# A change to a kernel

A Trainium2 kernel in raw Bass. Each change is traced through the code before it is run; then its result is given, and at the end why.

## The inputs

From the reference program:

~~~python
kernel_name = 'mk_cond_resid_d4_seqx_r4_b1aca9'
~~~

The reference program's inputs, by name, type and shape:

~~~text
x: float32 [64, 64, 256]
cond_8: float32 [64, 8]
L0_cond_skill_gate: float32 [8, 256, 1024]
L0_cond_skill_up: float32 [8, 256, 1024]
L0_cond_skill_down: float32 [8, 1024, 256]
L0_cond_shared_gate: float32 [256, 1024]
L0_cond_shared_up: float32 [256, 1024]
L0_cond_shared_down: float32 [1024, 256]
L1_cond_weight: float32 [8, 256, 256]
L1_cond_mask: float32 [256, 256]
L1_cond_bias: float32 [256]
L2_cond_W_base: float32 [256, 256]
L2_cond_b_base: float32 [256]
L2_cond_As: float32 [8, 16, 256]
L2_cond_Bs: float32 [8, 256, 16]
L3_cond_W_up: float32 [8, 512, 256]
L3_cond_b_up: float32 [8, 512]
L3_cond_W_gate: float32 [8, 512, 256]
L3_cond_b_gate: float32 [8, 512]
L3_cond_W_down: float32 [8, 256, 512]
L3_cond_b_down: float32 [8, 256]
~~~

## The kernel

This version passes the check below. Parts that the changes do not touch are left out, as marked.

~~~python
from contextlib import ExitStack
import concourse.bass as bass
from concourse import mybir
F32 = mybir.dt.float32
F32R = mybir.dt.float32r
I32 = mybir.dt.int32
ALU = mybir.AluOpType
ACT = mybir.ActivationFunctionType
AX = mybir.AxisListType
P = 128
NB, S, D = 64, 64, 256
E = 8
# ... lines 13 to 15 left out
NSH = NB // 2
NR0 = (2 * NB + E) // 2
FIRST = 4
EARLY = 16
LATE = NSH - EARLY
UE, UL = EARLY // 2, LATE // 2
NU = NSH // 2
TURNLESS = 2 * (EARLY - FIRST)
S0, S1 = EARLY, EARLY + NR0
# ... lines 25 to 27 left out
G3 = (NB + E) // 2
# ... lines 29 to 38 left out
NBIAS = 2 * I3 + D
BSLOTS = NBIAS // D
NGATHER = 8
# ... lines 42 to 45 left out
def build(nc, x, xT, cond, condT, w0, w1, mask, b1, w2, b2, w3, b3, out):
    mixes = nc.dram_tensor("mixes", (WPIECES, P, NU * P), F32, kind="Internal").ap()
    x3 = nc.dram_tensor("x3", (NB, S, D), F32, kind="Internal").ap()
    with ExitStack() as ctx:
        def sb(name, shape, dt=F32):
            return ctx.enter_context(nc.sbuf_tensor(name, shape, dt))
        def sem(name):
            return ctx.enter_context(nc.semaphore(name))
# ... lines 54 to 59 left out
        routing = sb("routing", [P, 1720])
# ... lines 61 to 102 left out
        iota_slot = rt[:, 0:SLOTS0]
        T1, T2, TW = (rt[:, 136 * k:136 * k + 136] for k in range(1, 4))
        T3 = rt[:, 544:616]
        small = rt[:, 616:900]
        tri, ones = rt[:, 900:964], rt[:, 964:1092]
        condt = rt[:, 1092:1100]
        passed = rt[:, 1100:1100 + 7 * NR0]
        ended = rt[:, 1600:1600 + NR0]
# ... lines 111 to 115 left out
        tab = [routing[0:1, 2 * NR0 + SLOTS * k:2 * NR0 + SLOTS * (k + 1)] for k in range(5)]
# ... lines 117 to 122 left out
        low_ps = [bank[7], bank[5]]
        turn2_ps = bank[5]
        up3_ps, gate3_ps, out3_ps = bank[0:2], bank[2:4], bank[6:8]
        turn3_ps, turnh_ps = bank[4], bank[5]
        first_in = [sem(f"first_in{i}") for i in range(6)]
# ... lines 128 to 134 stand in the diff
        mixed_in = [sem(f"mixed_in{k}") for k in range(2)]
        mixed_out = [sem(f"mixed_out{k}") for k in range(2)]
        spilled = [sem(f"spilled{k}") for k in range(NSTAGE)]
        zeros_made = sem("zeros_made")
        route_step = sem("route_step")
# ... lines 140 to 154 left out
        down_done, acc_done, add_step = sem("down_done"), sem("acc_done"), sem("add_step")
        cross_done, join_step, x1_done, t1_done = sem("cross_done"), sem("join_step"), sem("x1_done"), sem("t1_done")
        x1t_done, l1_done = sem("x1t_done"), sem("l1_done")
        z_done, kept_done, t2_done = sem("z_done"), sem("kept_done"), sem("t2_done")
# ... lines 159 to 161 left out
        x3_done, x3_stored = sem("x3_done"), sem("x3_stored")
        gathered_in = [sem(f"gathered_in{k}") for k in range(NGATHER)]
# ... lines 164 to 175 left out
        def _(sp):
            def load_x(g, p, slot=None):
                for j in range(2):
# ... lines 179 to 183 left out
                    sp.dma_start(dst, xT[bass.ds(b, 1)].rearrange("a p c s -> p (a c) s")).then_inc(xraw_in[p], 16)
# ... lines 185 to 189 left out
            def first_piece(i):
                sp.dma_start(first_raw[i], w0[0, :, i * PIECE:(i + 1) * PIECE]).then_inc(first_in[i], 16)
            def spill(n):
                for k in range(2):
                    sp.wait_ge(mixed_out[k], 2 * n + 2)
                sp.dma_start(mixes[n], staged[n % NSTAGE]).then_inc(spilled[n % NSTAGE], 16)
            def load_mix(u, buffer, after=None):
                if after is not None:
                    sp.wait_ge(l1_done, after)
                src = mixes.rearrange("q p (u n) -> u p q n", u=NU)[bass.ds(u, 1)].rearrange("a p q n -> p (a q) n")
                sp.dma_start(mats[buffer].rearrange("p (q n) -> p q n", q=WPIECES), src).then_inc(mix_in[buffer], 16)
            sp.dma_start(condt, cond).then_inc(cond_in, 16)
# ... lines 202 to 208 left out
            for e in range(E):
                sp.dma_start(y_rep[e::E, :], condT[e:e + 1, :].broadcast_to([P // E, NB])).then_inc(cond_rows_in, 16)
            sp.wait_ge(xl_done, 1)
            load_x(2, 0)
            home_x(1)
            sp.wait_ge(xl_done, 2)
# ... lines 215 to 219 left out
            def load_shared(g):
                sp.wait_ge(xl_done, g - 1)
                load_x(g, g % 2)
                home_x(g - 2)
            def load_skill(g, p):
                sp.wait_ge(xl_done, g - 1)
# ... lines 226 to 238 left out
            sp.wait_ge(tables_ready, 1)
# ... lines 240 to 245 left out
            for dst, src in ((b12, b1), (b2s, b2)):
                sp.dma_start(dst, src.rearrange("(a d) -> a d", a=1).broadcast_to([P, D])).then_inc(biases_in, 16)
# ... lines 248 to 253 left out
            def load_late(t):
                for k in range(2):
                    sp.wait_ge(xl_done, S1 + 2 * t + k - 1)
                    load_x(EARLY + 2 * t + k, k)
            def store_x3(n, u):
                sp.wait_ge(x3_done, 2 * n + 2)
                sp.dma_start(x3.rearrange("(u t j) s d -> u (j s) t d", t=2, j=2)[bass.ds(u, 1)]
                             .rearrange("a p t d -> p (a t) d"),
                             x3out.rearrange("p (t d) -> p t d", t=2)).then_inc(x3_stored, 16)
            load_late(0)
            load_late(1)
            sp.wait_ge(down_done, 2 * S1)
            load_mix(0, 0)
            load_mix(1, 1)
            load_late(2)
            load_mix(UE, 0, after=2)
            store_x3(0, 0)
            load_mix(2, 1, after=4)
            store_x3(1, 1)
            load_mix(UE + 1, 0, after=6)
            with sp.Fori(2, UL - 1) as k:
                load_late(k + 1)
                store_x3(2 * k - 2, UE - 2 + k)
# ... lines 277 to 301 stand in the diff
            def put(i, p):
                batches = [sp.value_load(dest3[0:1, bass.ds(2 * i + j, 1)], min_val=0, max_val=NB + SLOTS3 - 1)
                           for j in range(2)]
                sp.wait_ge(y_done, i + 1)
# ... lines 306 to 313 stand in the diff
                    gather(NGATHER * ring + q + NGATHER, q)
            for i in range((G3 - NGATHER) // NGATHER * NGATHER, G3):
                put(i, i % 2)
                if i + NGATHER < G3:
                    gather(i + NGATHER, i % NGATHER)
            for k in range(2):
                sp.wait_ge(out_done[k], 32 * (G3 // 2))
        @block.gpsimd
        def _(pool):
# ... lines 323 to 325 left out
            iota(iota_slot, [[1, SLOTS0]], 0, 0)
            iota(small[:, 0:E], [[1, E]], -E, 0)
            iota(small[:, 8:9], [[0, 1]], -NONE, 1)
# ... lines 329 to 332 left out
            pool.memset(ident[:, :], 0.0).then_inc(consts_made, 1)
            pool.wait_ge(consts_made, 1)
            pool.affine_select(out=tri, in_=tri, compare_op=ALU.is_gt, fill=0.0, base=0,
                               pattern=[[1, NB]], channel_multiplier=-1)
            pool.affine_select(out=ident[:, :], in_=ident[:, :], compare_op=ALU.not_equal, fill=1.0,
                               base=0, pattern=[[-1, P]], channel_multiplier=1).then_inc(consts_made, 1)
# ... lines 339 to 342 left out
            def split(k, at, done, first):
                hi, lo = Wh[:, at:at + PIECE], Wl[:, at:at + PIECE]
                pool.tensor_tensor(hi, raw[:, k, :], ones_like(PIECE), ALU.mult).then_inc(done, 1)
                pool.wait_ge(done, first + 1)
                pool.tensor_tensor(lo, raw[:, k, :], hi.bitcast(F32), ALU.subtract).then_inc(done, 1)
# ... lines 348 to 355 left out
            pool.tensor_tensor(y_diag, y_rep.unsqueeze(2).broadcast_to([P, NB, 4]),
                               diag.unsqueeze(1).broadcast_to([P, NB, 4]), ALU.mult).then_inc(y_step, 1)
            pool.wait_ge(y_step, 1)
            flat = acc[:, NB - 2, :]
            pool.tensor_tensor(yB, flat, ones_like(2 * P), ALU.mult).then_inc(y_step, 1)
# ... lines 361 to 367 left out
            for n in range(WPIECES):
                m, k = n // 2, n // 2 % 2
                if n % 2 == 0:
                    pool.wait_ge(raw_in[k], 16 * (m // 2) + 16)
                    pool.wait_ge(raw_in[2], 16 * m + 16)
                    pool.tensor_tensor(raw[:, k, :], raw[:, k, :], raw[:, 2, :], ALU.mult).then_inc(masked, 1)
# ... lines 374 to 389 left out
            def expert(turn, slot, this, after=None, end=None, stacks=False):
                if end is not None:
                    pool.wait_ge(down_done, end)
# ... lines 393 to 413 left out
            pool.memset(acc[:, NSH:NB + 1, :], 0.0).then_inc(zeros_made, 1)
            pool.wait_ge(down_done, 2 * EARLY)
# ... lines 416 to 420 left out
            expert(E - 1, 0, expert_at(chosen0, E - 1, E), 0,
                   end=pool.value_load(end0[0:1, E - 3:E - 2], min_val=2 * EARLY, max_val=2 * S1))
            expert(E, 1, 0, end=pool.value_load(end0[0:1, E - 2:E - 1], min_val=2 * EARLY, max_val=2 * S1))
            at_raw = [before[k] + 32 * (E + 1) for k in range(NRAW)]
            load(2, w2)
            pool.wait_ge(down_done, 2 * S1)
            pool.wait_ge(raw_in[2], at_raw[2] + 16)
            split(2, L2AT, l2_split, 0)
            def w3_piece(e, m):
                return w3[bass.ds(e, 1), :, m * PIECE:(m + 1) * PIECE].rearrange("a p n -> p (a n)")
            def expert3_in(turn, slot, this, after=None, end=None):
                if end is not None:
                    pool.wait_ge(down3_done, end)
                for m in range(3):
                    q = 3 * turn + m
                    pool.wait_ge(raw_in[q % 2], at_raw[q % 2] + 16 * (q // 2) + 16)
                    split(q % 2, slot * EXP3 + m * PIECE, split3, 2 * q)
                    if m == 0:
                        load(q % 2, w3_piece(this, 2))
                    elif after is not None:
                        load(q % 2, w3_piece(after, m - 1))
# ... lines 442 to 449 stand in the diff
                    after = chosen[(turn + 1) % 2] = expert_at(chosen3, turn + 1, E - 1)
                if turn == 2:
                    pool.wait_ge(lora_done, NSH)
                    pool.wait_ge(primed, 2)
                expert3_in(turn, (turn + 2) % 4, this, after, end=None if turn < 4 else
                           pool.value_load(end3[0:1, turn - 4:turn - 3], min_val=1, max_val=G3 + 1))
        @block.tensor
        def _(pe):
            def route_counts_():
                pe.wait_ge(consts_made, 2)
                pe.wait_ge(route_masks, 1)
                pe.wait_ge(hl_done, 3)
                both = small[:, 64:80]
                pe.matmul(turn_ps[0][0:NB, 0:16], tri, both, start=True, stop=True)
                pe.matmul(turn_ps[0][0:NB, 16:32], ones[:, 0:NB], both, start=True, stop=True).then_inc(route_counts, 1)
            def route_sums_():
                pe.wait_ge(route_slots, 1)
                pe.wait_ge(hl_done, 2 * FIRST - 1)
                colb = small[:, 8:9]
# ... lines 469 to 506 left out
            def down(g, p, h, e, n2, first=False):
# ... lines 508 to 516 left out
                if not isinstance(e, int):
# ... lines 518 to 525 left out
                    mm.then_inc(down_done, 1)
# ... lines 527 to 532 left out
                mm.then_inc(down_done, 1)
# ... lines 534 to 552 left out
            def down_shared(g, q, outs=out_ps, slot=0, out_free=acc_done, freed=None):
                n2 = 2 * g + q
                pe.wait_ge(hl_done, n2 + 1)
                if q == 0:
                    pe.wait_ge(out_free, g if freed is None else freed)
# ... lines 558 to 568 left out
                mm.then_inc(down_done, 1)
# ... lines 570 to 622 left out
            pe.wait_ge(consts_made, 2)
# ... lines 624 to 647 left out
            def down_late(k, q, first=False):
                if first:
                    down_shared(token(k), q, outs=pair_out_ps, slot=1, out_free=acc_done, freed=S1 - 1)
                else:
                    down_shared(token(k), q, outs=pair_out_ps, slot=1, out_free=x1_done, freed=2 * k + 1)
            def turn_x1(n, first=False):
                pe.wait_ge(x1_done, n + 1)
                if first:
                    pe.wait_ge(hl_done, 2 * S1 - 1)
                else:
                    pe.wait_ge(z_done, n)
                for c in range(4):
                    mm = pe.transpose(chunk(side_ps, c), chunk(x1, c), ident[:, :])
                mm.then_inc(t1_done, 1)
            def layer1(n, buffer):
                pe.wait_ge(x1t_done, n + 1)
                pe.wait_ge(mix_in[buffer], 8 * (n - buffer) + 16)
                for pair in range(2):
                    for c in range(DC):
                        m = mats[buffer][:, PIECE * c:PIECE * (c + 1)].rearrange("p (q b r) -> p b q r", q=8, b=4)
                        for j in range(2):
                            ps = side_ps[S * j:S * (j + 1), D * pair:D * (pair + 1)].rearrange("p (q r) -> p q r", q=8)
                            mm = pe.matmul(ps, x1t[:, 2 * pair + c, S * j:S * (j + 1)], m[:, 2 * pair + j],
                                           start=(pair == 0 and c == 0), stop=(c == DC - 1), skip_group_check=True)
                    mm.then_inc(l1_done, 1)
            def turn_x2(n, first=False):
                pe.wait_ge(z_done, n + 1)
                if first:
                    pe.wait_ge(hl_done, 2 * S1)
                else:
                    pe.wait_ge(x3_done, 2 * n)
                for pair in range(2):
                    for c in range(DC):
                        at = 2 * c + pair
                        mm = pe.transpose(chunk(turn2_ps, at), chunk(z, 2 * pair + c), ident[:, :])
                mm.then_inc(t2_done, 1)
            def base(n, first=False):
                pe.wait_ge(x2l_done, 2 * n + 2)
                if first:
                    pe.wait_ge(l2_split, 2)
                    pe.wait_ge(acc_done, S1)
# ... lines 689 to 698 left out
            def lora(n):
                at = L2AT + 3 * D
                for pair in range(2):
                    pe.wait_ge(rl_done, 2 * n + pair + 1)
                    rh, rl = (chunk(t, pair) for t in rsplit)
                    for r, w in ((rh, Wh), (rh, Wl), (rl, Wh)):
                        mm = pe.matmul(low_ps[pair][:, 0:D], r, w[:, at:at + D], start=False, stop=(r is rl),
                                       skip_group_check=True)
                    mm.then_inc(lora_done, 1)
# ... lines 708 to 711 left out
            last = load_expert(S1 - 1)
# ... lines 713 to 722 left out
            layer1(0, 0)
            down_late(0, 1)
            turn_x2(0, first=True)
            up_gate_late(1, 1, 0)
            base(0, first=True)
            def unit(k, xset, last=False):
                n = 2 * k - 1
                down_late(k - 1, 2)
                turn_ranks(n - 1)
                turn_x1(n)
                up_gate_late(k, xset, 1)
                lora(n - 1)
                layer1(n, 1)
                down_late(k - 1, 3)
                turn_x2(n)
                up_gate_late(k, xset, 2)
                base(n)
                down_late(k, 0)
                turn_ranks(n)
                turn_x1(n + 1)
                up_gate_late(k, xset, 3)
                lora(n)
# ... lines 745 to 751 stand in the diff
            with pe.Fori(1, UL // 2 - 1) as two:
                unit(2 * two, 0)
# ... lines 754 to 777 stand in the diff
                    mm = pe.transpose(chunk(turn3_ps, c), chunk(gathered[q], c), ident[:, :])
                mm.then_inc(t3_done, 1)
            def load_expert3(i):
                return pe.value_load(turn3[0:1, bass.ds(i, 1)], min_val=0, max_val=E - 1)
            def up_gate3(i, p, e):
                at = ((e + 2) % 4) * EXP3
                pe.wait_ge(x3l_done, i + 1)
                pe.wait_ge(split3, 6 * e + 4)
                for ps, k, pre, done in ((up3_ps[p], 0, up_pre, up3_done), (gate3_ps[p], 1, gate_pre, gate3_done)):
                    pe.wait_ge(pre, i + 1)
                    for c in range(DC):
                        wh, wl = weights(at + k * PIECE + c * 512, 512)
                        for x, w in ((x3h, wh), (x3h, wl), (x3l, wh)):
                            mm = pe.matmul(ps[:, :], chunk(x, c), w, start=False, stop=(c == 1 and x is x3l),
                                           skip_group_check=True)
                    mm.then_inc(done, 1)
# ... lines 794 to 800 left out
            def down3(i, p, e):
# ... lines 802 to 806 left out
                for c in range(4):
                    wh, wl = weights(at + c * D, D)
                    for h, w in ((h3h, wh), (h3h, wl), (h3l, wh)):
                        mm = pe.matmul(ps, chunk(h, c), w, start=False, stop=(c == 3 and h is h3l),
                                       skip_group_check=True)
                mm.then_inc(down3_done, 1)
            def step3(i, q, before=True, after=True, after2=True, first=False, e_before=None):
                p = q % 2
                if before:
                    down3(i - 1, 1 - p, e_before)
                if after:
                    e_after = load_expert3(i + 1)
                turn_h(i, first=first)
                if after:
                    up_gate3(i + 1, 1 - p, e_after)
                e_before = load_expert3(i)
                if after2:
# ... lines 824 to 831 stand in the diff
                e = step3(i, i, e_before=e)
            down3(3, 1, e)
            with pe.Fori(0, G3 // NGATHER - 1) as ring:
                for k in range(NGATHER):
                    i, q = NGATHER * ring + 4 + k, (4 + k) % NGATHER
                    e = step3(i, q, before=k > 0, e_before=e)
                down3(NGATHER * ring + 3 + NGATHER, 1, e)
            for i in range(G3 - NGATHER, G3):
                e = step3(i, i % NGATHER, before=i > G3 - NGATHER, after=i < G3 - 1, after2=i < G3 - 2, e_before=e)
            down3(G3 - 1, 1, e)
        @block.scalar
        def _(act):
            act.wait_ge(route_max, 1)
            act.activation(small[:, 32:40], condt, ACT.Exp, bias=small[:, 17:18],
                           accum_out=small[:, 18:19]).then_inc(route_exp, 1)
            act.activation(small[:, 283:284], condt[:, 0:1], ACT.Gelu_apprx_tanh)
            def split_x(g, p, free=None, xset=1):
                act.wait_ge(xraw_in[p], 16 * (g - p) + 32)
                if free is not None:
# ... lines 851 to 857 left out
            def hidden_hi(h, n2, first=False, skipped=0):
                act.wait_ge(turn_done, n2 + 1 - skipped)
                if not first:
                    act.wait_ge(down_done, n2 - 1)
                act.activation(hh[h], turn_ps[h][:, :], ACT.Copy).then_inc(hh_done, 1)
            def hidden_hi_shared(h, n2):
                act.wait_ge(hid_done, n2 + 1)
                act.wait_ge(down_done, n2 - 1)
# ... lines 866 to 942 left out
            def hi(arrived, count, dst, src, done, free=None, freed=None):
                act.wait_ge(arrived, count)
# ... lines 945 to 955 left out
            def cross_over(n, u, first=False):
                if first:
                    act.wait_ge(acc_done, S1)
                else:
                    act.wait_ge(z_done, n)
# ... lines 961 to 964 left out
            def x1_out(n):
                act.wait_ge(t1_done, n + 1)
                act.activation(X1[:, :], side_ps[:, :], ACT.Copy).then_inc(x1t_done, 1)
            def x2_hi(n):
                act.wait_ge(t2_done, n + 1)
                for c in range(DC):
                    op = act.activation(x2h[:, 2 * P * c:2 * P * (c + 1)], turn2_ps[:, 2 * P * c:2 * P * (c + 1)],
                                        ACT.Identity, bias=b1c[:, c:c + 1])
                op.then_inc(x2h_done, 1)
            def ranks_hi(n):
                for pair in range(2):
                    act.wait_ge(turnr_done, 2 * n + pair + 1)
                    act.activation(rsplit[0][:, P * pair:P * (pair + 1)], low_ps[pair][:, 3 * P:4 * P], ACT.Copy)\
                        .then_inc(rh_done, 1)
# ... lines 979 to 994 left out
            def unit(k, xset, last=False):
                n = 2 * k - 1
                ranks_hi(n - 1)
                x1_out(n)
# ... lines 999 to 1001 left out
                x2_hi(n)
                cross_over(n + 1, UE - 1 + k)
                if not last:
                    split_unit(k + 1, 1 - xset)
                gelu_late(k, 2)
                ranks_hi(n)
                x1_out(n + 1)
# ... lines 1009 to 1011 left out
                x2_hi(n + 1)
                cross_over(n + 2, NU - 1 if last else k + 1)
                if not last:
                    gelu_late(k + 1, 0)
            unit(1, 1)
            with act.Fori(1, UL // 2 - 1) as two:
                unit(2 * two, 0)
# ... lines 1019 to 1028 stand in the diff
                rows_ = acc[:, bass.ds(BSLOTS * e + part, slots), :].rearrange("p a d -> p (a d)")
                act.activation(ps[:, 0:slots * D], rows_, ACT.Copy).then_inc(done, 1)
            def up_bias(i, p, e, first=False):
                if not first:
                    act.wait_ge(silu_done, i - 1)
                bias_in_psum(e, up3_ps[p], 0, 2, up_pre)
# ... lines 1035 to 1048 left out
            def step3(i, p, before=True, after=True, after2=True, first=False, second=False):
                if before:
                    hi(turnh_done, i, h3h, turnh_ps[:, :], h3h_done,
                       *((None, None) if second else (down3_done, i)))
                silu(i, p, first=first)
                if after2:
                    e = bias_turn(i + 2)
                    up_bias(i + 2, p, e)
                if after:
                    hi(t3_done, i + 2, x3h, turn3_ps[:, 0:D], x3h_done, gate3_done, i + 1)
                if after2:
# ... lines 1060 to 1075 stand in the diff
            step3(G3 - 1, 1, after=False, after2=False)
            hi(turnh_done, G3, h3h, turnh_ps[:, :], h3h_done, down3_done, G3)
        @block.vector
        def _(dve):
            count = [0]
            def done(op):
                count[0] += 1
                op.then_inc(route_step, 1)
                dve.wait_ge(route_step, count[0])
            TT, TS, STT = dve.tensor_tensor, dve.tensor_scalar, dve.scalar_tensor_tensor
            eid = small[:, 0:E]
            colb = small[:, 8:9]
            def col(k):
                return small[:, k:k + 1]
            m1, i1, m2, i2, nm1, ssum, w1c, w2c, rc, pos1, pos2, pos3 = (
                col(k) for k in (16, 19, 20, 21, 17, 18, 22, 23, 24, 25, 26, 27))
            ex, junk = small[:, 32:40], small[:, 40:48]
            M1, M2 = small[:, 48:56], small[:, 56:64]
            both = small[:, 64:80].rearrange("b (a e) -> b a e", a=2)
            Mt, M3 = both[:, 0, :], both[:, 1, :]
            cond2 = small[:, 80:88]
            def first_of(values, top, index, mask):
                done(TS(junk, values, top, None, ALU.is_ge))
                done(TT(junk, junk, eid, ALU.mult))
                done(dve.tensor_reduce(index, junk, AX.X, ALU.min))
                done(TS(mask, eid, index, None, ALU.is_equal))
            def route_choose():
                dve.wait_ge(cond_in, 16)
                done(dve.tensor_reduce(m1, condt, AX.X, ALU.max))
                TS(nm1, m1, -1.0, None, ALU.mult).then_inc(route_max, 1)
                dve.wait_ge(consts_made, 2)
# ... lines 1107 to 1112 left out
            def blocks(k):
                return small[:, k:k + 16].rearrange("b (a e) -> b a e", a=2)
            def route_weights():
                dve.wait_ge(route_exp, 1)
                done(dve.reciprocal(rc, ssum))
                done(TS(ex, ex, rc, None, ALU.mult))
                for m, w in ((M1, w1c), (M2, w2c)):
                    done(TT(junk, ex, m, ALU.mult))
                    done(dve.tensor_reduce(w, junk, AX.X, ALU.add))
                done(TT(rc, w1c, w2c, ALU.add))
                done(dve.reciprocal(rc, rc))
                for w in (w1c, w2c):
                    done(TT(w, w, rc, ALU.mult))
                    done(TS(col(28), w, TOP_SCALE, None, ALU.mult))
                    done(STT(w, w, 1.0 - TOP_SCALE, col(28), ALU.mult, ALU.add))
            groups, sum1, sum2, ends, begins, places = (blocks(k) for k in (104, 120, 136, 152, 168, 184))
            present, turns = blocks(248), blocks(264)
            counts = small[:, 200:232]
            def running_sums(first, last):
                for a, b, k in ((first, sum1, 1), (sum1, sum2, 2), (sum2, last, 4)):
                    dve.tensor_copy(b[:, :, 0:k], a[:, :, 0:k])
                    done(TT(b[:, :, k:E], a[:, :, k:E], a[:, :, 0:E - k], ALU.add))
            def route_read_counts():
# ... lines 1136 to 1141 stand in the diff
                done(TS(ints, ints, 1, None, ALU.logical_shift_right))
# ... lines 1143 to 1148 stand in the diff
                    done(dve.tensor_reduce(pos, junk, AX.X, ALU.add))
                TS(T1, iota_slot, pos1, None, ALU.is_equal)
                TS(T3, iota_slot[:, 0:SLOTS3], pos3, None, ALU.is_equal)
                done(TS(T2, iota_slot, pos2, None, ALU.is_equal))
                done(TS(TW, T1, w1c, None, ALU.mult))
                done(STT(TW, T2, w2c, TW, ALU.mult, ALU.add))
                TT(T1, T1, T2, ALU.add).then_inc(route_slots, 1)
# ... lines 1156 to 1162 stand in the diff
                for a, n in ((0, NR0), (1, G3)):
                    done(TT(picks, by_turn(turns[:, a, :]), iota_slot[:, 0:E].unsqueeze(2).broadcast_to([NB, E, E]),
                            ALU.is_equal))
                    done(TT(picks, picks, by_turn(present[:, a, :]), ALU.mult))
                    done(TT(terms, picks, by_turn(eid), ALU.mult))
                    done(dve.tensor_reduce(begins[:, a, :], terms, AX.X, ALU.add))
                    done(TS(junk, ends[:, a, :], float(-n), None, ALU.add))
                    done(TT(terms, picks, by_turn(junk), ALU.mult))
                    done(dve.tensor_reduce(places[:, a, :], terms, AX.X, ALU.add))
                TS(chosen0[:, :], begins[0:1, 0, :], float(E + 1), float(E), ALU.add, ALU.min)
                TS(chosen3[:, :], begins[0:1, 1, :], float(E), float(E - 1), ALU.add, ALU.min)
# ... lines 1174 to 1190 stand in the diff
                dve.wait_ge(route_sums, 1)
                for j in range(2):
                    half = slice(S * j, S * (j + 1))
                    dve.tensor_copy(weight0[half, :], turn_ps[0][half, SLOTS + j:SLOTS + SLOTS0:2])
                TS(batch, turn_ps[0][0:1, 0:SLOTS], float(NONE), None, ALU.add).then_inc(route_read, 1)
            def route_sources():
                done(dve.tensor_copy(slot_row, iota_slot[0:1, 0:SLOTS3]))
                dve.wait_ge(route_read, 2)
                TS(source[:, :], batch, float(NB - 1), None, ALU.min)
                done(dve.tensor_copy(whole, batch))
            def route_parts():
                done(TS(odd, whole, 1, None, ALU.bitwise_and))
                done(TS(whole, whole, 1, None, ALU.logical_shift_right))
                for j in range(2):
                    op = TS(flag[:, j::2], odd[:, j::2], float(j), float(NSH), ALU.not_equal, ALU.mult)
                done(op)
                done(TT(part, whole, flag, ALU.add))
            def route_dests():
                done(TS(flag, batch, float(NONE), float(NB), ALU.is_ge, ALU.mult))
                done(TT(part, part, flag, ALU.add))
                TS(place[:, :], part, float(NONE), None, ALU.min)
# ... lines 1212 to 1214 left out
                TT(dest3[:, :], b3_, f3, ALU.add).then_inc(tables_ready, 1)
# ... lines 1216 to 1230 left out
            def split_x(g, p, xset=1):
                dve.wait_ge(xh_done, g + 1)
                TT(xl[xset][p], xraw[p], xh[xset][p].bitcast(F32), ALU.subtract).then_inc(xl_done, 1)
            def hidden(h, n2, turned=None):
# ... lines 1235 to 1240 left out
                TT(hid[h], up_ps[h][:, :], gl[h], ALU.mult).then_inc(hid_done, 1)
            def hidden_lo(h, n2):
                dve.wait_ge(hh_done, n2 + 1)
                TT(hl[h], turn_ps[h][:, :], hh[h].bitcast(F32), ALU.subtract).then_inc(hl_done, 1)
            def hidden_lo_shared(h, n2):
                dve.wait_ge(hh_done, n2 + 1)
                TT(hl[h], hid[h], hh[h].bitcast(F32), ALU.subtract).then_inc(hl_done, 1)
            def add_shared(g, p, pairs=False):
                dve.wait_ge(down_done, 2 * (g - p) + 4 if pairs else 2 * g + 2)
                dve.wait_ge(x_in_acc, 16 * (g - p) + 32)
                at = acc[:, bass.ds(g, 1), :].rearrange("p a d -> p (a d)")
                TT(at, out_ps[p][:, 0:D], at, ALU.add).then_inc(acc_done, 1)
# ... lines 1253 to 1286 left out
            def add(g, p):
                batches = [dve.value_load(place[0:1, bass.ds(2 * (g - S0) + j, 1)], min_val=0, max_val=NONE)
                           for j in range(2)]
                dve.wait_ge(down_done, 2 * g + 2)
# ... lines 1291 to 1319 left out
            def first_piece(n, i):
                dve.wait_ge(first_hi, n)
                TT(Wl[:, i * PIECE:(i + 1) * PIECE], first_raw[i], Wh[:, i * PIECE:(i + 1) * PIECE].bitcast(F32),
                   ALU.subtract).then_inc(first_ready, 1)
            route_choose()
            TS(diag_int, diag_int, 3, None, ALU.logical_shift_right).then_inc(diag_step, 1)
            dve.wait_ge(diag_step, 1)
            TS(diag_int, diag_int, 3, None, ALU.bitwise_and).then_inc(diag_step, 1)
            dve.wait_ge(diag_step, 2)
            TS(diag, diag_int, 0.0, None, ALU.is_equal).then_inc(diag_ready, 1)
# ... lines 1330 to 1353 left out
            dve.wait_ge(x_in_acc, 32 * NU)
# ... lines 1355 to 1362 left out
            def hidden_lo_late(k, q):
                hidden_lo_shared(q % 2, 2 * (S1 + 2 * k) + q)
# ... lines 1365 to 1369 left out
            def join(n, u, late=None):
                dve.wait_ge(cross_done, n + 1)
                op = TT(x1, x1, homes(u), ALU.add)
                if late is None:
                    op.then_inc(x1_done, 1)
                else:
                    op.then_inc(join_step, 1)
                    dve.wait_ge(join_step, late + 1)
                    dve.wait_ge(down_done, 2 * (S1 + 2 * late) + 4)
                    TT(x1, pair_ps[:, :], x1, ALU.add).then_inc(x1_done, 1)
            def mixed_x(n):
                dve.wait_ge(l1_done, 2 * n + 2)
                TT(z, side_ps[:, :], x1, ALU.add).then_inc(z_done, 1)
            def keep(n):
                dve.wait_ge(z_done, n + 1)
                TT(kept_both, z.rearrange("p (k d) -> p k d", k=2),
                   b12.unsqueeze(1).broadcast_to([P, 2, D]), ALU.add).then_inc(kept_done, 1)
            def x2_lo(n):
                dve.wait_ge(x2h_done, n + 1)
                for c in range(DC):
                    at = slice(2 * P * c, 2 * P * (c + 1))
                    STT(x2l[:, at], turn2_ps[:, at], b1c[:, c:c + 1], x2h[:, at].bitcast(F32),
                        ALU.add, ALU.subtract).then_inc(x2l_done, 1)
            def weigh(n, u):
                for pair in range(2):
# ... lines 1395 to 1397 left out
                    STT(ranks[pair].rearrange("p (e r) -> p e r", e=E),
                        low_ps[pair][:, D:D + E * R].rearrange("p (e r) -> p e r", e=E),
                        ALPHA / R, y, ALU.mult, ALU.mult).then_inc(ranks_done, 1)
            def ranks_lo(n):
                for pair in range(2):
                    dve.wait_ge(rh_done, 2 * n + pair + 1)
                    at = slice(P * pair, P * (pair + 1))
                    TT(rsplit[1][:, at], low_ps[pair][:, 3 * P:4 * P], rsplit[0][:, at].bitcast(F32),
                       ALU.subtract).then_inc(rl_done, 1)
            def finish(n, first=False):
                dve.wait_ge(kept_done, n + 1)
                if not first:
                    dve.wait_ge(x3_stored, 16 * n)
                for pair in range(2):
                    dve.wait_ge(lora_done, 2 * n + pair + 1)
                    at = slice(D * pair, D * (pair + 1))
                    TT(x3out[:, at], low_ps[pair][:, 0:D], kept[:, at], ALU.add).then_inc(x3_done, 1)
# ... lines 1415 to 1425 left out
            TT(b12, b12, b2s, ALU.add).then_inc(biases_added, 1)
# ... lines 1427 to 1431 left out
            hidden_lo_late(0, 2)
            join(1, 1)
            hidden_lo_late(0, 3)
            hidden_late(1, 0)
            def unit(k, xset, before, last=False, second=False):
# ... lines 1437 to 1439 left out
                hidden_lo_late(k, 0)
                hidden_late(k, 1)
                finish(n - 1, first=second)
# ... lines 1443 to 1445 left out
                join(n + 1, UE - 1 + k, late=k - 1)
                if not last:
                    split_unit(k + 1, 1 - xset)
                hidden_lo_late(k, 1)
                hidden_late(k, 2)
                weigh(n, k)
                ranks_lo(n)
                hidden_lo_late(k, 2)
# ... lines 1454 to 1465 stand in the diff
                unit(2 * two, 0, UE - 2 + 2 * two)
# ... lines 1467 to 1482 stand in the diff
                if not first:
                    dve.wait_ge(turnh_done, i)
                TT(hid3, gate3_ps[p][:, :], act3, ALU.mult).then_inc(hid3_done, 1)
            def finish3(i, q, first=False):
                dve.wait_ge(down3_done, i + 2)
                if not first:
                    dve.wait_ge(out_done[q % 2], 16 * (i - q % 2))
                TT(result[q % 2], out3_ps[q % 2][:, 0:D], gathered[q], ALU.add).then_inc(y_done, 1)
            def lo(i, dst, src, hi, hi_done, done_):
                dve.wait_ge(hi_done, i)
                TT(dst, src, hi.bitcast(F32), ALU.subtract).then_inc(done_, 1)
            def step3(i, q, before=True, after=True, first=False, early=False):
                if before:
                    lo(i, h3l, turnh_ps[:, :], h3h, h3h_done, h3l_done)
                hidden3(i, q % 2, first=first)
                if after:
                    lo(i + 2, x3l, turn3_ps[:, 0:D], x3h, x3h_done, x3l_done)
# ... lines 1500 to 1505 stand in the diff
            step3(3, 3)
            with dve.Fori(0, G3 // NGATHER - 1) as ring:
                for k in range(NGATHER):
                    step3(NGATHER * ring + 4 + k, (4 + k) % NGATHER)
            for i in range(G3 - NGATHER, G3):
                step3(i, i % NGATHER, after=i < G3 - 1)
            lo(G3, h3l, turnh_ps[:, :], h3h, h3h_done, h3l_done)
            finish3(G3 - 1, (G3 - 1) % NGATHER)
def kernel(x, cond_8, L0_cond_skill_gate, L0_cond_skill_up, L0_cond_skill_down, L0_cond_shared_gate,
# ... lines 1515 to 1542 left out
    b3 = np.concatenate([np.asarray(b) for b in (L3_cond_b_up, L3_cond_b_gate, L3_cond_b_down)], axis=1)
# ... lines 1544 to 1560 left out
~~~

## The check

Each version is built for the chip and then run in the instruction-level simulator with its race detector on. The run must end, and the outputs must be finite and agree with the reference within bounds. A version can fail by a data race, a semaphore race, a deadlock, NaN or inf, wrong values, a read of memory that it has not written, or a refusal by the build. The simulator fills memory that was never written with NaN and refuses most reads of bytes that still belong to an earlier tile.

## Change 1, to the kernel above

~~~diff
--- before.py
+++ after.py
@@ -128,7 +128,7 @@
         first_hi, first_ready = sem("first_hi"), sem("first_ready")
         x_in_acc = sem("x_in_acc")
         cond_in, cond_wide_in = sem("cond_in"), sem("cond_wide_in")
-        consts_made, bias3_in = sem("consts_made"), sem("bias3_in")
+        consts_made, bias3_in, bias3_last = sem("consts_made"), sem("bias3_in"), sem("bias3_last")
         cond_rows_in, y_step, y_ready = sem("cond_rows_in"), sem("y_step"), sem("y_ready")
         stack_hi, stack_lo = sem("stack_hi"), sem("stack_lo")
         masked, mix_in = sem("masked"), [sem(f"mix_in{k}") for k in range(2)]
@@ -277,25 +277,24 @@
                 load_mix(k + 1, 1, after=4 * k)
                 store_x3(2 * k - 1, k)
                 load_mix(UE + k, 0, after=4 * k + 2)
-            store_x3(2 * UL - 4, UE + UL - 3)
-            load_mix(NU - 1, 1, after=4 * UL - 4)
-            store_x3(2 * UL - 3, UL - 1)
-            def load_bias3(turns):
+            def load_bias3(turns, arrived):
                 for t in turns:
                     e = sp.value_load(chosen3[0:1, t:t + 1], min_val=0, max_val=E - 1)
                     sp.dma_start(acc[:, BSLOTS * t:BSLOTS * (t + 1), :].rearrange("p a d -> p (a d)"),
-                                 b3[bass.ds(e, 1)].broadcast_to([P, NBIAS])).then_inc(bias3_in, 16)
+                                 b3[bass.ds(e, 1)].broadcast_to([P, NBIAS])).then_inc(arrived, 16)
+            store_x3(2 * UL - 4, UE + UL - 3)
+            load_mix(NU - 1, 1, after=4 * UL - 4)
             sp.wait_ge(x1_done, NU - 2)
-            load_bias3(range(3))
+            load_bias3((0, 1, 2, 3, 4, 7), bias3_in)
+            sp.wait_ge(x1_done, NU - 1)
+            load_bias3((5,), bias3_in)
+            store_x3(2 * UL - 3, UL - 1)
             store_x3(2 * UL - 2, UE + UL - 2)
-            sp.wait_ge(x1_done, NU)
-            load_bias3(range(3, E))
-            store_x3(2 * UL - 1, UE + UL - 1)
-            def gather(i, q, after=False):
+            def gather(i, q, after=None):
                 batches = [sp.value_load(source[0:1, bass.ds(SLOTS0 + 2 * i + j, 1)], min_val=0, max_val=NB - 1)
                            for j in range(2)]
-                if after:
-                    sp.wait_ge(x3_stored, 16 * NU)
+                if after is not None:
+                    sp.wait_ge(x3_stored, 16 * after)
                 for j, b in enumerate(batches):
                     sp.dma_start(gathered[q][S * j:S * (j + 1), :], x3[bass.ds(b, 1)].rearrange("a s d -> (a s) d"))\
                         .then_inc(gathered_in[q], 16)
@@ -306,8 +305,14 @@
                 for j, b in enumerate(batches):
                     sp.dma_start(out[bass.ds(b, 1)].rearrange("a s d -> (a s) d"),
                                  result[p][S * j:S * (j + 1), :]).then_inc(out_done[p], 16)
-            for i in range(NGATHER):
-                gather(i, i, after=i == 0)
+            gather(0, 0, after=NU - 1)
+            gather(1, 1)
+            store_x3(2 * UL - 1, UE + UL - 1)
+            gather(2, 2, after=NU)
+            for i in range(3, NGATHER):
+                gather(i, i)
+            sp.wait_ge(x1_done, NU)
+            load_bias3((6,), bias3_last)
             with sp.Fori(0, (G3 - NGATHER) // NGATHER) as ring:
                 for q in range(NGATHER):
                     put(NGATHER * ring + q, q % 2)
@@ -442,8 +447,9 @@
             chosen = [expert_at(chosen3, t, E - 1) for t in range(2)]
             for m in range(2):
                 load(m, w3_piece(chosen[0], m))
+            pool.wait_ge(down_done, 2 * S1 + 2 * LATE - 2)
+            expert3_in(0, 2, chosen[0], chosen[1])
             pool.wait_ge(down_done, 2 * S1 + 2 * LATE)
-            expert3_in(0, 2, chosen[0], chosen[1])
             for turn in range(1, E):
                 this, after = chosen[turn % 2], None
                 if turn < E - 1:
@@ -745,7 +751,10 @@
                 layer1(n + 1, 0)
                 down_late(k, 1)
                 turn_x2(n + 1)
-                if not last:
+                if last:
+                    down_late(k, 2)
+                    down_late(k, 3)
+                else:
                     up_gate_late(k + 1, 1 - xset, 0)
                 base(n + 1)
             unit(1, 1)
@@ -754,24 +763,21 @@
                 unit(2 * two + 1, 1)
             unit(UL - 2, 0)
             unit(UL - 1, 1, last=True)
-            down_late(UL - 1, 2)
+            turn_x1(NU - 1)
             turn_ranks(NU - 2)
-            down_late(UL - 1, 3)
-            lora(NU - 2)
-            turn_x1(NU - 1)
-            layer1(NU - 1, 1)
-            turn_x2(NU - 1)
             pe.wait_ge(hid_done, 2 * S1 + 2 * LATE)
             for ps in (*up3_ps, *gate3_ps):
                 prime(ps[:, :])
             prime(out3_ps[0][:, 0:D]).then_inc(primed, 1)
+            lora(NU - 2)
+            layer1(NU - 1, 1)
+            turn_x2(NU - 1)
             base(NU - 1)
             turn_ranks(NU - 1)
-            lora(NU - 1)
             def turn_x3(i, q, first=False):
                 pe.wait_ge(gathered_in[q], 32 // NGATHER * (i - q) + 32)
                 if first:
-                    pe.wait_ge(x3_done, 2 * NU)
+                    pe.wait_ge(z_done, NU)
                 else:
                     pe.wait_ge(x3l_done, i)
                 for c in range(DC):
@@ -824,8 +830,10 @@
                     turn_x3(i + 2, (q + 2) % NGATHER)
                 return e_before
             turn_x3(0, 0, first=True)
+            lora(NU - 1)
+            up_gate3(0, 0, load_expert3(0))
+            pe.wait_ge(x3_done, 2 * NU)
             prime(out3_ps[1][:, 0:D]).then_inc(primed, 1)
-            up_gate3(0, 0, load_expert3(0))
             turn_x3(1, 1)
             e = step3(0, 0, before=False, first=True)
             for i in range(1, 4):
@@ -1019,10 +1027,8 @@
                 unit(2 * two + 1, 1)
             unit(UL - 2, 0)
             unit(UL - 1, 1, last=True)
+            x1_out(NU - 1)
             ranks_hi(NU - 2)
-            x1_out(NU - 1)
-            x2_hi(NU - 1)
-            ranks_hi(NU - 1)
             def bias_turn(i):
                 return act.value_load(turn3[0:1, bass.ds(i, 1)], min_val=0, max_val=E - 1)
             def bias_in_psum(e, ps, part, slots, done):
@@ -1060,16 +1066,21 @@
                     gate_bias(i + 2, p, e)
                 out_bias(i, p, first=first or second)
             act.wait_ge(primed, 1)
-            act.wait_ge(bias3_in, 16 * E)
+            act.wait_ge(bias3_in, 16 * (E - 1))
             for i in range(2):
                 e = bias_turn(i)
                 up_bias(i, i, e, first=True)
                 gate_bias(i, i, e, first=True)
+            x2_hi(NU - 1)
+            ranks_hi(NU - 1)
             hi(t3_done, 1, x3h, turn3_ps[:, 0:D], x3h_done)
             step3(0, 0, before=False, first=True)
             act.wait_ge(primed, 2)
             step3(1, 1, second=True)
-            with act.Fori(1, G3 // 2 - 1) as pair:
+            step3(2, 0)
+            step3(3, 1)
+            act.wait_ge(bias3_last, 16)
+            with act.Fori(2, G3 // 2 - 1) as pair:
                 step3(2 * pair, 0)
                 step3(2 * pair + 1, 1)
             step3(G3 - 2, 0, after2=False)
@@ -1136,6 +1147,13 @@
                 dve.wait_ge(route_counts, 1)
                 dve.tensor_copy(counts, turn_ps[0][0:NB, 0:32]).then_inc(route_read, 1)
                 dve.wait_ge(route_read, 1)
+            largest3, top3, index3, shift3, turns3 = small[:, 232:240], *(small[:, k:k + 1] for k in (240, 241, 242, 243))
+            def rotate3(values, period):
+                done(TT(junk, largest3, values, ALU.mult))
+                done(dve.tensor_reduce(shift3, junk, AX.X, ALU.add))
+                done(TS(values, values, shift3, None, ALU.subtract))
+                done(TS(junk, values, 0.0, None, ALU.is_lt))
+                done(STT(values, junk, period, values, ALU.mult, ALU.add))
             def route_places():
                 ints = small[:, 88:104].bitcast(I32)
                 done(TS(ints, counts[:, 16:32], 1.0, None, ALU.add))
@@ -1143,6 +1161,11 @@
                 done(dve.tensor_copy(groups, ints.rearrange("b (a e) -> b a e", a=2)))
                 running_sums(groups, ends)
                 done(TT(begins, ends, groups, ALU.subtract))
+                totals3 = counts[:, 24:32]
+                done(dve.tensor_reduce(top3, totals3, AX.X, ALU.max))
+                first_of(totals3, top3, index3, largest3)
+                rotate3(begins[:, 1, :], ends[:, 1, E - 1:E])
+                done(TT(ends[:, 1, :], begins[:, 1, :], groups[:, 1, :], ALU.add))
                 done(STT(places, begins, 2.0, counts[:, 0:16].rearrange("b (a e) -> b a e", a=2), ALU.mult, ALU.add))
                 for m, a, pos in ((M1, 0, pos1), (M2, 0, pos2), (M1, 1, pos3)):
                     done(TT(junk, places[:, a, :], m, ALU.mult))
@@ -1156,7 +1179,9 @@
             def route_turns():
                 done(TS(present, groups, 0.0, None, ALU.is_gt))
                 running_sums(present, turns)
+                dve.tensor_copy(turns3, turns[:, 1, E - 1:E])
                 done(TT(turns, turns, present, ALU.subtract))
+                rotate3(turns[:, 1, :], turns3)
                 picks, terms = (passed[:, k:k + E * E].rearrange("b (t e) -> b t e", t=E) for k in (0, E * E))
                 def by_turn(t):
                     return t.unsqueeze(1).broadcast_to([NB, E, E])
@@ -1174,17 +1199,17 @@
                 TS(end0[:, :], places[0:1, 0, :], float(NR0 + EARLY), 2.0, ALU.add, ALU.mult)
                 done(TS(end3[:, :], places[0:1, 1, :], float(G3 + 1), None, ALU.add))
             def passed_groups(a):
-                n = (NR0, G3)[a]
-                return passed[:, 0:n * (E - 1)].rearrange("b (n k) -> b n k", n=n), n
+                n, k = ((NR0, E - 1), (G3, E))[a]
+                return passed[:, 0:n * k].rearrange("b (n k) -> b n k", n=n), n, k
             def route_passed(a):
-                v, n = passed_groups(a)
-                done(TT(v, iota_slot[:, 0:n].unsqueeze(2).broadcast_to([NB, n, E - 1]),
-                        ends[:, a, 0:E - 1].unsqueeze(1).broadcast_to([NB, n, E - 1]), ALU.is_ge))
-                done(TT(v, v, present[:, a, 0:E - 1].unsqueeze(1).broadcast_to([NB, n, E - 1]), ALU.mult))
+                v, n, k = passed_groups(a)
+                done(TT(v, iota_slot[:, 0:n].unsqueeze(2).broadcast_to([NB, n, k]),
+                        ends[:, a, 0:k].unsqueeze(1).broadcast_to([NB, n, k]), ALU.is_ge))
+                done(TT(v, v, present[:, a, 0:k].unsqueeze(1).broadcast_to([NB, n, k]), ALU.mult))
             def route_group_turns(a, turn_of):
-                v, n = passed_groups(a)
+                v, n, _ = passed_groups(a)
                 done(dve.tensor_reduce(ended[:, 0:n], v, AX.X, ALU.add))
-                done(dve.tensor_copy(turn_of[:, :], ended[0:1, 0:n]))
+                done(TS(turn_of[:, :], ended[0:1, 0:n], float(E - 1), None, ALU.min))
             batch, flag, part = (tab[k] for k in range(3))
             whole, odd = (tab[k].bitcast(I32) for k in (3, 4))
             def route_read_sums():
@@ -1454,12 +1479,13 @@
                 hidden_late(k, 3)
                 finish(n)
                 mixed_x(n + 1)
+                if last:
+                    hidden_lo_late(k, 3)
                 keep(n + 1)
                 x2_lo(n + 1)
                 if not last:
                     join(n + 2, k + 1)
-                hidden_lo_late(k, 3)
-                if not last:
+                    hidden_lo_late(k, 3)
                     hidden_late(k + 1, 0)
             unit(1, 1, 0, second=True)
             with dve.Fori(1, UL // 2 - 1) as two:
@@ -1467,16 +1493,15 @@
                 unit(2 * two + 1, 1, UE - 1 + 2 * two)
             unit(UL - 2, 0, NU - 4)
             unit(UL - 1, 1, NU - 3, last=True)
+            join(NU - 1, NU - 1, late=UL - 1)
             weigh(NU - 2, NU - 2)
             ranks_lo(NU - 2)
-            join(NU - 1, NU - 1, late=UL - 1)
             finish(NU - 2)
             mixed_x(NU - 1)
             keep(NU - 1)
             x2_lo(NU - 1)
             weigh(NU - 1, NU - 1)
             ranks_lo(NU - 1)
-            finish(NU - 1)
             def hidden3(i, p, first=False):
                 dve.wait_ge(silu_done, i + 1)
                 dve.wait_ge(gate3_done, i + 1)
@@ -1500,6 +1525,7 @@
                 if before:
                     finish3(i - 1, (q - 1) % NGATHER, first=early)
             lo(1, x3l, turn3_ps[:, 0:D], x3h, x3h_done, x3l_done)
+            finish(NU - 1)
             step3(0, 0, before=False, first=True)
             step3(1, 1, early=True)
             step3(2, 2, early=True)
~~~

### Trace

1. The diff, hunk by hunk.
   - Adds the semaphore `bias3_last`.
   - SP: bias DMAs into `acc` are regrouped as turns 0–4 and 7, then 5, then 6. `store_x3` 13 moves later. `gather` takes a count, and gathers 0 and 1 precede the last store.
   - Pool: `expert3_in(0, 2, ...)` waits for `down_done` minus 2.
   - PE: the last `down_late` calls move into the unit. `turn_x1(NU-1)`, the primes (banks 0–3, 6), `lora(NU-1)` and `up_gate3(0)` move. `turn_x3` waits on `z_done`.
   - ACT: `x1_out`, `x2_hi`, `ranks_hi` and the bias loop are reordered, and `Fori` starts at 2.
   - DVE: `rotate3` in routing, a k=8 `passed`, a clamp, and moved `hidden_lo_late`, `join` and `finish`.

2. Constants: NSH=32, NR0=68, LATE=16, UE=UL=8, NU=16, S1=84, G3=36. The stores give n→u: 12→13, 13→7, 14→14, 15→15. If I3=512, from the 512-wide `up3_ps`, NBIAS is 1280 and BSLOTS is 5.

3. Could a bias DMA overwrite `acc` rows still to be joined? Turns 0–4 take slots 0–24, and turn 7 takes 35–39. `part` plus the `NSH` flag put pair rows at 2u, 2u+1 and crossed rows at 32+2u, 33+2u. After `x1_done` 14 only units 14 (28, 29, 60, 61) and 15 (30, 31, 62, 63) remain. Turn 5 takes 25–29, after `sp.wait_ge(x1_done, NU - 1)`. Turn 6 takes 30–34, after `x1_done` NU. The order holds; the `homes` and `cross_over` bodies are left out.

4. Can ACT read turn 6's bias too early? It has `bias3_in` = 7·16 = 112 at the first wait. Steps 0–3 read biases of groups 0–5. Each present expert has at least one group, so group i has turn at most i, hence at most 5. With few experts, a group past the end has a turn equal to the number present, still at most i. Group 6 is first read in step 4, behind `act.wait_ge(bias3_last, 16)`. Both semaphores are only met by full counts.

5. Can gather 0 or 1 read x3 rows that store 15 has not written? Unit 15 holds batches 60–63. `rotate3` subtracts the largest expert's begin, so that expert starts at place 0. Its tokens are ranked by `tri` in batch order. Each batch is counted once through M1 over 8 experts, so the largest has at least 8 tokens. Group 1 holds ranks 2 and 3; at least four larger batches follow rank 3, so its batch is at most 59. Stores 0–14 cover 0–59, and `after=NU - 1` demands 240 before store 15 is issued, so no later DMA can fill the count. Gather 2 waits for 256.

6. The routing arithmetic. `largest3` is 232:240 and the scalars are 240–243. Printed neighbours are `counts` to 231 and `present` from 248, so no overlap is printed. `totals3` is columns 24:32, the ones-matmul half for M3. `first_of` picks one index, so the mask has one bit. The period `ends[:, 1, 7]` is read before `ends` is rewritten. For begins 0,4,7 with total 10 and the second largest, the result is 6,0,3, and `ends = begins + groups` is right. `places` is computed afterwards, so positions follow the rotation.

7. `dve.tensor_copy(turns3, turns[:, 1, E - 1:E])` carries no increment and the next TT overwrites `turns`. Is that a race? ScalarE, VectorE and GpSimdE queues are strict FIFO according to the Trainium skill on PSUM, and its VectorE warning concerns a read after a write. Here the one-element read belongs to the earlier instruction. `turns3` is read only after two further `done` waits: the subtraction, then `rotate3`'s first product and reduction. The write-after-read carries some residual doubt with a detector, but nothing printed makes it a fault.

8. `passed` for a=1 now needs 36·8 = 288 columns of 476. All eight ends are counted because the last expert need no longer be the last turn. A slot past all groups counts to 8 at most and is clamped to 7. The a=0 size is unchanged.

9. Deadlock around store 13. SP waits for `x1_done` 15 first, that is DVE's `join(14)`. Before it DVE runs `finish(12)`, needing 192: stores 0–11. `finish(13)` needs 208, with store 12 already issued. `load_mix(NU - 1)` needs `l1_done` 28, from layer1(13). `finish(14)` needs 224, store 13, which waits only for `x3_done` 28. No cycle.

10. The end of the last unit. PE runs layer1(14), down (7,1), turn_x2(14), down (7,2), down (7,3), base(14). DVE runs mixed_x(14), `hidden_lo_late(7, 3)`, keep, x2_lo. Down (7,3) needs `hidden_lo_late(7, 3)`, which precedes `x2_lo`; turn_x2(14) precedes the downs, so ACT's `x2_hi` is not blocked. base(14) waits for `x2l_done` 30 afterwards. Consistent.

11. The tail order. PE: turn_x1(15), turn_ranks(14), primes, lora(14), layer1(15), turn_x2(15), base(15), turn_ranks(15), turn_x3(0), lora(15), up_gate3(0), wait `x3_done` 32. ACT: x1_out(15), ranks_hi(14), `primed` 1, biases, x2_hi, ranks_hi, hi. DVE: join(15), weigh, ranks_lo, finish(14), mixed_x(15), keep, x2_lo, weigh, ranks_lo, lo(1), finish(15). up_gate3(0) needs lo(1), which needs ACT's hi, which needs turn_x3(0), which needs gather 0 and hence `x3_done` 30. finish(15) needs lora(15), issued before up_gate3(0), and store 14's 240. This drains.

12. PSUM. turn_x3 writes bank 4 after `z_done` 16, which fits `side_ps` there, last read by mixed_x(15); its binding is left out. The bank 6 prime follows turn_x1(15), whose `x1_done` 16 comes after the join's read of `pair_ps`. Bank 7 is `low_ps[0]`, and its prime still waits for `x3_done` 32; bank 5's turn_h comes after the same wait. Banks 0–3 keep the `hid_done` wait. ACT's `x2_hi` reads bank 5 only.

13. Pool's earlier split: 2·84+32−2 = 198 is down (7,1), issued after up_gate_late(7,3), and MATMULs complete in program order by the Trainium skill on TensorE. So all up and gate reads are over; downs (7,2) and (7,3) remain. Whether slot 2 holds only up and gate pieces depends on the `w0` layout, which is left out. Slot 3 keeps the 200 wait, and slot 0 keeps `lora_done` 32 and `primed` 2.

14. Earlier writes to `gathered`, `x3h` and `x3l` overlap unit 15's tail; their placement is left out, so no fault can be claimed.

15. No printed line yields a failure. The riskiest new access is gather 1 ahead of the last store, closed by largest-first rotation with at least 8 tokens and `after=NU - 1`. Residual risk sits in the unseen weight layout and buffer aliases. A pass is forecast.

Verdict before the run: it passes the check (chance of passing: 75 in 100).

### Result

The version failed with a data race.

~~~text
RaceCondition: Single-core race (core 0)
WRITE(routing) without proper synchronization with prior op READ(routing) which is DVE instruction #104, but this WRITE is only synchronized with DVE instructions through #103.
Prior Instruction I-12482 : DVE TensorCopy wait:S[route_step]>=57 out=[dt.float32@routing_set+859:[[1720, 64], [1, 1]]] in=[dt.float32@routing_set+895:[[1720, 64], [1, 1]]] 
Current Instruction I-12483 : DVE TensorTensor out=[dt.float32@routing_set+880:[[1720, 64], [1, 16]]] in=[dt.float32@routing_set+880:[[1720, 64], [1, 16]], dt.float32@routing_set+864:[[1720, 64], [1, 16]]] op=AluOpType.subtract  update:S[route_step]++1
~~~

## Trying a fix

The message names WRITE(routing) by I-12483, the subtract into 16 columns from 880, against READ(routing) by DVE instruction #104, I-12482. That is `dve.tensor_copy(turns3, turns[:, 1, E - 1:E])`: 616 + 264 + 15 = 895 is read into 616 + 243 = 859. The next line, `done(TT(turns, turns, present, ALU.subtract))`, overwrites 880 to 895. The added copy has no increment, so the subtract is ordered only behind #103, the last running sum. Step 7 named this pair but let queue order excuse it. The repair must make the copy complete before the subtract issues. Wrapping it in `done` supplies an increment and wait on `route_step` while keeping the inclusive total for `rotate3`. In `running_sums` the bare copies write columns that the following TT neither reads nor writes; the other added routing operations use `done`.

~~~diff
--- before.py
+++ after.py
@@ -1180,5 +1180,5 @@
                 done(TS(present, groups, 0.0, None, ALU.is_gt))
                 running_sums(present, turns)
-                dve.tensor_copy(turns3, turns[:, 1, E - 1:E])
+                done(dve.tensor_copy(turns3, turns[:, 1, E - 1:E]))
                 done(TT(turns, turns, present, ALU.subtract))
                 rotate3(turns[:, 1, :], turns3)
~~~

The copy now raises `route_step` and DVE waits for that count before the subtract, so its read of column 895 is complete. The count is kept in `count`, later waits shift with it, and no printed line outside `done` uses `route_step`, so no deadlock follows. What remains is a fault that this early stop hid: the reordered tail, the early weight split into slot 2, or the early gathers into memory whose bindings are left out. The counts traced for them agree. Chance of passing: 85 in 100.

The patched version passed the check.

The run confirms that the added wait removes the reported race and that no other fault stops the check; the patched version was not run on a chip. The patch cures the fault at its only printed place. It keeps all of the change and gives up only the chance for the subtract to issue before the one-element copy has completed. The forecast's doubts about the tail, weights and gathers rested on left-out lines.

## Why change 1 failed

The rule comes from the message: queue order on VectorE does not count as ordering a write after an earlier read. A met wait that covers the read does. Before the change nothing read `turns` between the last wait of `running_sums` and the in-place subtract, so that wait covered every earlier access.

Harm on a chip is not run and not settled. The Trainium skill calls VectorE's queue strict FIFO and measures stale same-engine reads after a write, which is the other direction. An in-order datapath makes harm seem unlikely, which is an inference.

The trace in hindsight. Step 7 went wrong. It quoted the faulty line, named the overwriting TT and asked the right question, then closed it with strict FIFO. Issue order on the queue was taken as completion of the read. The step even noted "some residual doubt with a detector", although the check runs that detector.

The helper `done` in the printed code shows the convention: increment, then `dve.wait_ge(route_step, count[0])`. A bare copy in `running_sums` is no precedent, since the TT after it does not write what the copy reads. The source of the new copy is overwritten by the very next instruction.

A smaller slip in the same step: five `done` waits, not two, precede the first read of `turns3`, which is the last STT of `rotate3` (the subtract of `present`, then the product, the reduction, the subtract of `shift3` and the comparison). Those waits protect the value written to `turns3`, not the column that the copy reads. Step 15 repeats the error: its "No printed line yields a failure" is false for the line that step 7 had quoted. The patched version passed, so the check found no second fault.

The example in step 6 cannot occur. Begins 0, 4, 7 with a total of 10 mean sizes of 4, 3 and 3 groups, so the second expert is not the largest. The subtraction and the wrap that it shows are right for whichever expert the mask picks.

To carry over. When an inserted VectorE instruction reads bytes that a later instruction on the same queue overwrites, check that a wait or an explicit drain which covers the completion of the read stands before the overwrite; this race detector does not accept queue order for that.
